# A change to a kernel

A Trainium2 kernel in raw Bass. Each change is traced through the code before it is run; then its result is given, and at the end why.

## The inputs

From the reference program:

~~~python
kernel_name = 'mk_adaln_d1_jaxref_r8_2e1930'
~~~

The reference program's inputs, by name, type and shape:

~~~text
L0_attn_hidden_states: float32 [16, 256, 128]
L0_attn_in_proj_w: float32 [512, 128]
L0_attn_conv_w: float32 [256, 32, 4]
L0_attn_conv_b: float32 [256]
L0_attn_ln_g: float32 [256]
L0_attn_ln_b: float32 [256]
L0_attn_fc_w: float32 [128, 256]
L0_attn_fc_b: float32 [128]
L0_attn_cproj_w: float32 [256, 128]
L0_attn_cproj_b: float32 [256]
L0_attn_out_w: float32 [128, 256]
L0_ffn_slot_query: float32 [1, 16, 128]
L0_ffn_d_Wq: float32 [128, 128]
L0_ffn_d_Wk: float32 [128, 128]
L0_ffn_d_Wv: float32 [128, 128]
L0_ffn_d_Wo: float32 [128, 128]
L0_ffn_d_bq: float32 [128]
L0_ffn_d_bk: float32 [128]
L0_ffn_d_bv: float32 [128]
L0_ffn_d_bo: float32 [128]
L0_ffn_c_Wq: float32 [128, 128]
L0_ffn_c_Wk: float32 [128, 128]
L0_ffn_c_Wv: float32 [128, 128]
L0_ffn_c_Wo: float32 [128, 128]
L0_ffn_c_bq: float32 [128]
L0_ffn_c_bk: float32 [128]
L0_ffn_c_bv: float32 [128]
L0_ffn_c_bo: float32 [128]
L0_ffn_e_ln_g: float32 [16, 128]
L0_ffn_e_ln_b: float32 [16, 128]
L0_ffn_e_W1: float32 [16, 128, 512]
L0_ffn_e_b1: float32 [16, 512]
L0_ffn_e_Wg: float32 [16, 128, 512]
L0_ffn_e_bg: float32 [16, 512]
L0_ffn_e_W2: float32 [16, 512, 128]
L0_ffn_e_b2: float32 [16, 128]
L0_c: float32 [16, 128]
L0_wmod: float32 [128, 768]
~~~

## The kernel

This version passes the check below. Parts that the changes do not touch are left out, as marked.

~~~python
from contextlib import ExitStack
import numpy as np
import concourse.bass as bass
from concourse import mybir
F32 = mybir.dt.float32
ALU = mybir.AluOpType
ACT = mybir.ActivationFunctionType
AX_X = mybir.AxisListType.X
P = 128
D = 128
NS = 16
T = 256
TT = T // P
I = 256
IC = I // P
K = 4
CG = 32
G = I // CG
H = 16
DH = D // H
S = 16
HS = H * S
HC = HS // P
HPC = H // HC
F = 512
FC = F // P
Q = 32
EG = P // Q
NG = S // EG
JC = D // HC
EPS = 1e-5
R8 = float(1.0 / np.sqrt(DH))
def columns(parts):
    at, out = 0, {}
    for name, width in parts:
        out[name] = (at, at + width)
        at += width
    return out, at
SETUP_PARTS, SETUP_W = columns([
# ... lines 40 to 43 left out
LATE_PARTS, LATE_W = columns([
    ("c_wk", D), ("c_wv", D), ("e_g_t", S), ("e_b_t", S), ("e_b2_t", S)])
VEC = {n: i for i, n in enumerate([
    "conv_b0", "conv_b1", "ln_g0", "ln_g1", "ln_b0", "ln_b1", "cproj_b0", "cproj_b1", "fc_b",
    "d_bq", "d_bk", "d_bv", "d_bo", "c_bq", "c_bk", "c_bv", "c_bo"])}
def exists(b):
    return not isinstance(b, int) or 0 <= b < NS
def wait(eng, sem, count):
    if isinstance(count, int):
        count = min(count, NS)
        if count <= 0:
            return
    eng.wait_ge(sem, count)
def wait_alone(eng, sem, count, passed):
    wait(eng, sem, count)
    if not isinstance(count, int):
        eng.sem_inc(passed, 1)
def adaln_block_kernel(nc, x_tok, x_feat, setup_w, conv_w, late_w, e_w1, e_wg, e_w2, e_b1, e_bg, out):
    ctx = ExitStack()
    with ctx:
        def sb(name, *shape):
            return ctx.enter_context(nc.sbuf_tensor(name, [P, *shape], F32))
        def sem(name):
            return ctx.enter_context(nc.semaphore(name))
# ... lines 68 to 77 left out
        def carver(base):
            at = [0]
            def carve(*shape):
                a, b = at[0], at[0] + int(np.prod(shape))
                at[0] = b
                names = " ".join("abc"[:len(shape)])
                return base[:, a:b].rearrange(f"p ({names}) -> p {names}", **dict(zip("abc", shape)))
            return carve
        def part(name):
            a, b = SETUP_PARTS[name]
            return sw[:, a:b]
        def late(name):
            a, b = LATE_PARTS[name]
            return lw[:, a:b]
        def vec(name):
            a = SETUP_PARTS["vec"][0] + VEC[name]
            return sw[:, a:a + 1]
# ... lines 95 to 105 left out
        mod = sb("mod", 6, NS)
        gate_sign = sb("gate_sign", 2, NS)
        gate_bias = sb("gate_bias", 2, NS)
        conv_m = sb("conv_m", IC, K, P)
        conv_bh = sb("conv_bh", IC)
# ... lines 111 to 130 left out
        hn_t = sb("hn_t", K - 1 + T)
        g_tanh = carve(IC, T)
        g_silu2 = carve(IC, T)
# ... lines 134 to 136 left out
        z_tanh = carve(T)
        z_silu2 = carve(T)
        out_g = carve(T)
        x1 = carve(T)
        n2 = carve(TT, D)
        h2_t = carve(T)
        q_t = sb("q_t", NS, T)
        val = sb("val", TT, D)
# ... lines 145 to 160 left out
        ug = conv_bd[:, :, :, :].rearrange("p c k o -> p c (k o)")
        ug_t = conv_m
        ye = sb("ye", 2, D)
        o2_t = sb("o2_t", NS, S)
# ... lines 165 to 174 left out
        mx2 = sb("mx2", TT, H)
        sum2 = sb("sum2", TT, H)
        rsum2 = sb("rsum2", TT, H)
        s2_rows, p2_t = prob, prob_t
        ps = ctx.enter_context(nc.psum_tensor("ps", [P, 8, 512], F32))
        def bank(n, *shape):
            width = int(np.prod(shape))
            v = ps[:, n, 0:width]
            if len(shape) == 2:
                v = v.rearrange("p (a b) -> p a b", a=shape[0])
            return v
        gate_ps = bank(0, IC, T)
        conv_ps = bank(1, IC, T)
        hT_ps = bank(2, TT, I)
        pT_ps = bank(2, TT, HS)
        s_ps = bank(3, HC, T)
        av_ps = bank(3, HPC, S)
        y_ps = bank(4, TT, D)
        out_ps = bank(4, T)
        yT_ps = bank(5, T)
        hn_ps = bank(5, T)
        x1_ps = bank(6, TT, D)
        n2_ps = bank(6, T)
        q_ps = ps[:, 7, 0:T]
        v_ps = ps[:, 7, T:2 * T].rearrange("p (a b) -> p a b", a=TT)
# ... lines 200 to 203 left out
        late_in = sem("late_in")
        expert_in = sem("expert_in")
        zeroed = sem("zeroed")
        (c_tanh_ok, c_ready, conv_m_mm, slot_q_mm, mod_mm, fc_g_ok, fc_mean_mm, slot_bd_ok, key_q_mm, out_m_mm,
         bias_mm, dve_chain) = (sem(n) for n in [
             "c_tanh_ok", "c_ready", "conv_m_mm", "slot_q_mm", "mod_mm", "fc_g_ok", "fc_mean_mm", "slot_bd_ok",
             "key_q_mm", "out_m_mm", "bias_mm", "dve_chain"])
        setup_done_dve = sem("setup_done_dve")
        setup_done_act = sem("setup_done_act")
        pool_ready = sem("pool_ready")
        ev = {n: sem(n) for n in [
            "st1_ok", "mv1_ok", "ve1_ok", "rs1_ok", "n1_ok", "hn_mm", "hn_ok", "gate_mm", "gtanh_ok", "gsilu_ok",
            "conv_mm", "h_ok", "hT_mm", "y_mm", "sth_ok", "mvh_ok", "veh_ok", "rsh_ok", "ys_ok", "yT_mm", "ztanh_ok",
            "zsilu_ok", "out_mm", "outg_ok", "x1_ok", "x1_kept", "x1_mm", "st2_ok", "mv2_ok", "ve2_ok", "rs2_ok", "n2_ok",
            "n2_mm", "h2_ok", "s_mm", "mx_ok", "mxb_ok", "ebias_ok", "exp_ok", "rsum_ok", "prob_ok", "qv_mm", "qv_ok", "pT_mm", "pT_ok",
            "av_mm", "attm_ok", "at_ok"]}
        o_mm, o_ok, oT_mm, e_chain, e_pool, eT_mm, he_ok = (sem(n) for n in [
            "o_mm", "o_ok", "oT_mm", "e_chain", "e_pool", "eT_mm", "he_ok"])
        u_mm, ub_ok, us_ok, ug_ok, ugT_mm, ugT_ok, ye_mm, ye_ok, yeT_mm, o2_ok, k2_mm, k2_ok = (sem(n) for n in [
            "u_mm", "ub_ok", "us_ok", "ug_ok", "ugT_mm", "ugT_ok", "ye_mm", "ye_ok", "yeT_mm", "o2_ok", "k2_mm",
            "k2_ok"])
        f = {n: sem("f_" + n) for n in [
            "k2bd_ok", "qs_ok", "v2bd_ok", "v2w_mm", "v2w_ok", "s2_mm", "mx2_ok", "s2_half", "s2_ok", "e2_half", "e2_ok", "sum2_ok", "rsum2_ok",
            "p2_half", "p2_ok", "p2T_mm", "p2T_ok", "y2_mm", "y2g_ok", "xo_ok"]}
        v2_mm, v2_ok = sem("v2_mm"), sem("v2_ok")
        stored = sem("stored")
        act_passed, dve_passed, pool_passed = sem("act_passed"), sem("dve_passed"), sem("pool_passed")
        block = ctx.enter_context(nc.Block())
        FIRST, LAST = -2, NS + 1
        LOOP = (2, NS - 2)
# ... lines 234 to 236 left out
        def _(sp):
# ... lines 238 to 258 left out
            with sp.Fori(0, NS) as t:
                sp.wait_ge(f["xo_ok"], t + 1)
                sp.dma_start(out[:, bass.ds(t, 1), :], xres[:, bass.ds(t, 1), :]).then_inc(stored, 16)
            sp.wait_ge(stored, 16 * NS)
        EXPERT_LOADS = 16 * (2 * EG + 3 * (S // 4))
        @block.gpsimd
        def _(pool):
# ... lines 266 to 271 left out
            def rsqrt(mv, ve, rs, mv_ok, ve_ok, rs_ok, b):
                wait(pool, mv_ok, b + 1)
                nc.gpsimd.tensor_tensor(ve[:, :], mv[:, :, 1], eps[:, :], ALU.add).then_inc(ve_ok, 1)
                wait(pool, ve_ok, b + 1)
                nc.gpsimd.tensor_tensor(rs[:, :], ve[:, :], half_neg[:, :], ALU.pow).then_inc(rs_ok, 1)
            def slot(t):
                if exists(t):
                    rsqrt(mvh, veh, rsh, ev["mvh_ok"], ev["veh_ok"], ev["rsh_ok"], t)
                if exists(t + 2):
                    rsqrt(mv1, ve1, rs1, ev["mv1_ok"], ev["ve1_ok"], ev["rs1_ok"], t + 2)
                if exists(t):
                    wait_alone(pool, ev["outg_ok"], t + 1, pool_passed)
                    xs = xres[:, bass.ds(t, 1), :].rearrange("p a t -> p (a t)")
                    nc.gpsimd.tensor_tensor(x1[:, :], xs, out_g[:, :], ALU.add).then_inc(ev["x1_ok"], 1)
                    wait_alone(pool, ev["x1_ok"], t + 1, pool_passed)
                    nc.gpsimd.tensor_copy(xs, x1[:, :]).then_inc(ev["x1_kept"], 1)
                if exists(t):
                    rsqrt(mv2, ve2, rs2, ev["mv2_ok"], ev["ve2_ok"], ev["rs2_ok"], t)
# ... lines 290 to 297 left out
            pool.wait_ge(e_chain, 2)
            nc.gpsimd.tensor_tensor(ve3[:, :], mv3[:, :, 1], eps[:, :], ALU.add).then_inc(e_pool, 1)
            pool.wait_ge(e_pool, 1)
            nc.gpsimd.tensor_tensor(rs3[:, :], ve3[:, :], half_neg[:, :], ALU.pow).then_inc(e_pool, 1)
            def keys(t):
                wait_alone(pool, f["s2_mm"], t, pool_passed)
                kb = k2_t[:, bass.ds(t, 1), :].broadcast_to([P, H, S])
                nc.gpsimd.tensor_tensor(k2_bd[:, :, :], kb, mask_j.unsqueeze(2).broadcast_to([P, H, S]),
                                        ALU.mult).then_inc(f["k2bd_ok"], 1)
            def values(t):
                wait_alone(pool, f["v2w_mm"], t, pool_passed)
                vb = v2_t[:, bass.ds(t, 1), :].broadcast_to([P, H, S])
                nc.gpsimd.tensor_tensor(v2t_bd[:, :, :], vb, mask_j.unsqueeze(2).broadcast_to([P, H, S]),
                                        ALU.mult).then_inc(f["v2bd_ok"], 1)
            def residual2(t):
                wait_alone(pool, f["y2g_ok"], t + 1, pool_passed)
                xs = xres[:, bass.ds(t, 1), :].rearrange("p a t -> p (a t)")
                nc.gpsimd.tensor_tensor(xs, xs, y2g[:, :], ALU.add).then_inc(f["xo_ok"], 1)
            def slot2(t):
                if exists(t + 1):
                    keys(t + 1)
                if exists(t):
                    values(t)
                if exists(t - 2):
                    residual2(t - 2)
# ... lines 323 to 332 left out
        def _(act):
            act.wait_ge(setup_in, 16)
            nc.scalar.activation(c_tanh[:, :], part("c_t"), ACT.Tanh, scale=0.5).then_inc(c_tanh_ok, 1)
            for c in range(IC):
                act.wait_ge(conv_m_mm, 1 + c)
                nc.scalar.mul(conv_m[:, c, :, :], bank(1 + c, K, P), 0.5)
            act.wait_ge(key_q_mm, 1)
            nc.scalar.copy(key_q[:, :, :], bank(6, HC, P))
            act.wait_ge(out_m_mm, 1)
            nc.scalar.mul(out_m[:, :], bank(5, D), 0.5).then_inc(setup_done_act, 1)
            act.wait_ge(setup_done_dve, 1)
            def modulated(dst, src, scale_at, shift_at, b):
                return nc.scalar.activation(dst, src, ACT.Identity, bias=mod[:, shift_at, bass.ds(b, 1)],
                                            scale=mod[:, scale_at, bass.ds(b, 1)])
            def slot(t):
                if exists(t):
                    wait(act, ev["rsh_ok"], t + 1)
                    wait(act, ev["y_mm"], t + 1)
                    wait(act, ev["yT_mm"], t)
                    for i in range(TT):
                        ins = nc.scalar.activation(y_s[:, i, :], y_ps[:, i, :], ACT.Identity, scale=rsh[:, i:i + 1])
                    ins.then_inc(ev["ys_ok"], 1)
                if exists(t + 1):
                    wait(act, ev["gate_mm"], t + 2)
                    nc.scalar.activation(g_tanh[:, :, :], gate_ps, ACT.Tanh, scale=0.5).then_inc(ev["gtanh_ok"], 1)
                if exists(t - 1):
                    wait_alone(act, ev["n2_mm"], t, act_passed)
                    modulated(h2_t[:, :], n2_ps, 4, 3, t - 1).then_inc(ev["h2_ok"], 1)
                if exists(t):
                    wait(act, ev["yT_mm"], t + 1)
                    nc.scalar.activation(z[:, :], yT_ps, ACT.Identity, bias=z_bias[:, 0:1])
                    nc.scalar.activation(z_tanh[:, :], yT_ps, ACT.Tanh, bias=z_bias[:, 1:2],
                                         scale=0.5).then_inc(ev["ztanh_ok"], 1)
                if exists(t):
                    wait_alone(act, ev["out_mm"], t + 1, act_passed)
                    nc.scalar.activation(out_g[:, :], out_ps, ACT.Identity, bias=gate_bias[:, 0, bass.ds(t, 1)],
                                         scale=mod[:, 2, bass.ds(t, 1)]).then_inc(ev["outg_ok"], 1)
                if exists(t - 1):
                    wait(act, ev["ebias_ok"], t)
                    for c in range(HC):
                        ins = nc.scalar.activation(prob[:, c, :], s_ps[:, c, :], ACT.Exp, bias=ebias[:, c:c + 1],
                                                   accum_out=psum[:, c:c + 1])
                    ins.then_inc(ev["exp_ok"], 1)
                if exists(t - 1):
                    wait_alone(act, ev["qv_mm"], t, act_passed)
                    nc.scalar.copy(val[:, :, :], v_ps)
                    nc.scalar.activation(q_t[:, bass.ds(t - 1, 1), :].rearrange("p a t -> p (a t)"), q_ps, ACT.Identity,
                                         bias=bq8[:, :], scale=R8).then_inc(ev["qv_ok"], 1)
                if exists(t - 1):
                    wait(act, ev["pT_mm"], t)
                    nc.scalar.copy(prob_t[:, :, :], pT_ps).then_inc(ev["pT_ok"], 1)
                if exists(t + 2):
                    wait_alone(act, ev["hn_mm"], t + 3, act_passed)
                    modulated(hn_t[:, K - 1:K - 1 + T], hn_ps, 1, 0, t + 2).then_inc(ev["hn_ok"], 1)
            for t in range(FIRST, LOOP[0]):
                slot(t)
            with act.Fori(*LOOP) as t:
                slot(t)
            for t in range(LOOP[1], LAST + 1):
                slot(t)
            def silus(g):
                act.wait_ge(ub_ok, 2 * g + 1)
                nc.scalar.activation(us[:, g % 2, :], ub[:, g % 2, :], ACT.Silu)
                act.wait_ge(ub_ok, 2 * g + 2)
                if g >= 2:
                    act.wait_ge(ug_ok, g - 1)
                nc.scalar.activation(gs[:, g % 2, :], gb_[:, g % 2, :], ACT.Silu).then_inc(us_ok, 1)
            def hidden_t(g):
                act.wait_ge(ugT_mm, g + 1)
                if g >= 2:
                    act.wait_ge(ye_mm, g - 1)
                nc.scalar.copy(ug_t[:, g % 2, :, :], bank(2, FC, P)).then_inc(ugT_ok, 1)
            def outputs(g):
                act.wait_ge(ye_mm, g + 1)
                nc.scalar.copy(ye[:, g % 2, :], bank(3, D)).then_inc(ye_ok, 1)
# ... lines 408 to 415 left out
            def queries2(b):
                wait_alone(act, f["s2_mm"], b, act_passed)
                nc.scalar.copy(q_s[:, :], q_t[:, bass.ds(b, 1), :].rearrange("p a t -> p (a t)")
                               ).then_inc(f["qs_ok"], 1)
            def slot2(t):
# ... lines 421 to 435 left out
                if exists(t - 2):
                    wait_alone(act, f["y2_mm"], t - 1, act_passed)
                    wait_alone(act, f["xo_ok"], t - 2, act_passed)
                    nc.scalar.activation(y2g[:, :], bank(4, T), ACT.Identity, bias=gate_bias[:, 1, bass.ds(t - 2, 1)],
                                         scale=mod[:, 5, bass.ds(t - 2, 1)]).then_inc(f["y2g_ok"], 1)
            queries2(0)
            for t in range(0, LOOP2[0]):
# ... lines 443 to 448 left out
        def _(pe):
            def mm(dst, lhs, rhs, first=True, last=True):
                return nc.tensor.matmul(dst, lhs, rhs, start=first, stop=last)
            def flip(dst, src):
                return nc.tensor.transpose(dst, src, ident)
            pe.wait_ge(setup_in, 16)
            mm(bank(7, S), part("d_wq"), part("slot_t")).then_inc(slot_q_mm, 1)
            pe.wait_ge(conv_in, 16 * G)
            for c in range(IC):
                mm(ps[:, 1 + c, :], w_h[:, c, :], conv_bd[:, c, :, :]).then_inc(conv_m_mm, 1)
            pe.wait_ge(c_ready, 1)
            for m in range(6):
                ins = mm(ps[:, 0, m * NS:(m + 1) * NS], wmod[:, m, :], c_silu[:, :])
            ins.then_inc(mod_mm, 1)
            pe.wait_ge(fc_g_ok, 1)
            pe.wait_ge(pool_ready, 1)
            for c in range(IC):
                ins = mm(bank(3, D), means[:, :], fc_g[:, c, :], c == 0, c == IC - 1)
            ins.then_inc(fc_mean_mm, 1)
            pe.wait_ge(slot_bd_ok, 1)
            mm(bank(6, HS), part("d_wk_t"), slot_bd[:, :, :]).then_inc(key_q_mm, 1)
            for c in range(IC):
                ins = mm(bank(5, D), cproj[:, c, :], out_t[:, c, :], c == 0, c == IC - 1)
            ins.then_inc(out_m_mm, 1)
            for c in range(IC):
                mm(ps[:, 4, 0:1], fc_t[:, c, :], vec(f"ln_b{c}"), c == 0, c == IC - 1)
            for c in range(IC):
                mm(ps[:, 4, 1:2], out_t[:, c, :], vec(f"cproj_b{c}"), c == 0, c == IC - 1)
            for c in range(HC):
                mm(ps[:, 4, 2 + c:3 + c], slot_bd[:, c * HPC:(c + 1) * HPC, :], vec("d_bk"))
            mm(ps[:, 4, 4:5], part("d_wo"), vec("d_bv"))
            mm(ps[:, 4, 5:6], part("c_wo"), vec("c_bv")).then_inc(bias_mm, 1)
            pe.wait_ge(setup_done_act, 1)
            pe.wait_ge(setup_done_dve, 1)
            def norm_to_features(b):
                wait(pe, ev["n1_ok"], b + 1)
                wait(pe, ev["ztanh_ok"], b - 1)
                for i in range(TT):
                    ins = flip(hn_ps[:, i * P:(i + 1) * P], n1[:, i, :])
                ins.then_inc(ev["hn_mm"], 1)
            def gate(b):
                wait(pe, ev["hn_ok"], b + 1)
                wait(pe, ev["gsilu_ok"], b)
                for c in range(IC):
                    ins = mm(gate_ps[:, c, :], w_gate[:, c, :], hn_t[:, K - 1:K - 1 + T])
                ins.then_inc(ev["gate_mm"], 1)
            def conv(b, c, taps):
                if c == 0 and taps[0] == 0:
                    wait(pe, ev["h_ok"], b)
                for k in taps:
                    ins = mm(conv_ps[:, c, :], conv_m[:, c, k, :], hn_t[:, k:k + T], k == 0, k == K - 1)
                if c == IC - 1 and taps[-1] == K - 1:
                    ins.then_inc(ev["conv_mm"], 1)
            def inner_product(b):
                wait(pe, ev["h_ok"], b + 1)
                wait(pe, ev["pT_ok"], b - 1)
                for i in range(TT):
                    for c in range(IC):
                        ins = flip(hT_ps[:, i, c * P:(c + 1) * P], h[:, c, i * P:(i + 1) * P])
                ins.then_inc(ev["hT_mm"], 1)
                wait(pe, ev["outg_ok"], b)
                for i in range(TT):
                    for c in range(IC):
                        ins = mm(y_ps[:, i, :], h[:, c, i * P:(i + 1) * P], fc_c[:, c, :], c == 0, c == IC - 1)
                ins.then_inc(ev["y_mm"], 1)
            def inner_to_features(b):
                wait(pe, ev["ys_ok"], b + 1)
                wait(pe, ev["hn_ok"], b + 2)
                for i in range(TT):
                    ins = flip(yT_ps[:, i * P:(i + 1) * P], y_s[:, i, :])
                ins.then_inc(ev["yT_mm"], 1)
            def project_out(b):
                wait(pe, ev["zsilu_ok"], b + 1)
                for c in range(IC):
                    mm(out_ps, out_t[:, c, :], h[:, c, :], c == 0, False)
                mm(out_ps, out_m[:, :], z_silu2[:, :], False, True).then_inc(ev["out_mm"], 1)
            def residual_to_tokens(b):
                wait(pe, ev["x1_ok"], b + 1)
                wait(pe, ev["h2_ok"], b)
                for i in range(TT):
                    ins = flip(x1_ps[:, i, :], x1[:, i * P:(i + 1) * P])
                ins.then_inc(ev["x1_mm"], 1)
            def norm2_to_features(b):
                wait(pe, ev["n2_ok"], b + 1)
                for i in range(TT):
                    ins = flip(n2_ps[:, i * P:(i + 1) * P], n2[:, i, :])
                ins.then_inc(ev["n2_mm"], 1)
            def scores(b):
                wait(pe, ev["h2_ok"], b + 1)
                wait(pe, ev["attm_ok"], b)
                for c in range(HC):
                    ins = mm(s_ps[:, c, :], key_q[:, c, :], h2_t[:, :])
                ins.then_inc(ev["s_mm"], 1)
            def queries_values(b):
                wait(pe, ev["qv_ok"], b)
                mm(q_ps, part("c_wq"), h2_t[:, :])
                for i in range(TT):
                    ins = mm(v_ps[:, i, :], h2_t[:, i * P:(i + 1) * P], part("d_wv"))
                ins.then_inc(ev["qv_mm"], 1)
            def prob_to_tokens(b):
                wait(pe, ev["prob_ok"], b + 1)
                wait(pe, ev["sth_ok"], b + 2)
                for i in range(TT):
                    for c in range(HC):
                        ins = flip(pT_ps[:, i, c * P:(c + 1) * P], prob[:, c, i * P:(i + 1) * P])
                ins.then_inc(ev["pT_mm"], 1)
            def attend(b):
                wait(pe, ev["pT_ok"], b + 1)
                wait(pe, ev["qv_ok"], b + 1)
                for i in range(TT):
                    for c in range(HC):
                        j = slice(c * JC, (c + 1) * JC)
                        ins = mm(av_ps[j], val[:, i, j], prob_t[:, i, c * P:(c + 1) * P], i == 0, i == TT - 1)
                ins.then_inc(ev["av_mm"], 1)
            def slot(t):
                if exists(t):
                    inner_product(t)
                if exists(t + 1):
                    gate(t + 1)
                    conv(t + 1, 0, range(0, K // 2))
                if exists(t - 1):
                    norm2_to_features(t - 1)
                if exists(t):
                    inner_to_features(t)
                if exists(t + 1):
                    conv(t + 1, 0, range(K // 2, K))
                if exists(t - 1):
                    scores(t - 1)
                if exists(t):
                    project_out(t)
                if exists(t - 1):
                    queries_values(t - 1)
                if exists(t + 1):
                    conv(t + 1, 1, range(0, K // 2))
                if exists(t):
                    residual_to_tokens(t)
                if exists(t - 1):
                    prob_to_tokens(t - 1)
                if exists(t + 1):
                    conv(t + 1, 1, range(K // 2, K))
                if exists(t - 1):
                    attend(t - 1)
                if exists(t + 2):
                    norm_to_features(t + 2)
            for t in range(FIRST, LOOP[0]):
                slot(t)
            with pe.Fori(*LOOP) as t:
                slot(t)
            for t in range(LOOP[1], LAST + 1):
                slot(t)
            pe.wait_ge(ev["at_ok"], NS)
            pe.wait_ge(late_in, 16)
            pe.wait_ge(expert_in, EXPERT_LOADS)
            mm(bank(0, NS * S), part("d_wo"), att_t[:, :, :]).then_inc(o_mm, 1)
            pe.wait_ge(o_ok, 1)
            for i in range(2):
# ... lines 605 to 611 left out
            def hidden(g):
                for n, w in ((4, w1), (6, wg)):
                    if g >= 2:
                        pe.wait_ge(ub_ok, 2 * (g - 2) + (1 if n == 4 else 2))
                    for j in range(EG):
                        ins = mm(ps[Q * j:Q * j + Q, n + g % 2, :], he_t[:, EG * g + j, :], w[:, EG * g + j, :])
                    ins.then_inc(u_mm, 1)
            def hidden_to_rows(g):
                pe.wait_ge(ug_ok, g + 1)
                if g >= 1:
                    pe.wait_ge(ugT_ok, g)
                for k in range(FC):
                    ins = flip(ps[:, 2, k * P:(k + 1) * P], ug[:, g % 2, k * P:(k + 1) * P])
                ins.then_inc(ugT_mm, 1)
            def hidden_product(g):
                pe.wait_ge(ugT_ok, g + 1)
                if g >= 1:
                    pe.wait_ge(ye_ok, g)
                for k in range(FC):
                    for j in range(EG):
                        ins = mm(ps[Q * j:Q * j + Q, 3, 0:D], ug_t[:, g % 2, k, Q * j:Q * j + Q],
                                 w2[:, EG * g + j, k, :], k == 0, k == FC - 1)
                ins.then_inc(ye_mm, 1)
            def to_slots(g):
                pe.wait_ge(ye_ok, g + 1)
                if g >= 2:
                    pe.wait_ge(o2_ok, g - 1)
                flip(ps[:, g % 2, 0:P], ye[:, g % 2, :]).then_inc(yeT_mm, 1)
# ... lines 640 to 648 left out
            pe.wait_ge(o2_ok, NG)
            mm(bank(4, NS * S), late("c_wk"), o2_t[:, :, :]).then_inc(k2_mm, 1)
            mm(bank(5, NS * S), late("c_wv"), o2_t[:, :, :]).then_inc(v2_mm, 1)
            pe.wait_ge(v2_ok, 1)
            def scores2(b):
                wait(pe, f["k2bd_ok"], b + 1)
                wait(pe, f["qs_ok"], b + 1)
                wait(pe, f["s2_ok"], b)
                for i in range(TT):
                    ins = mm(ps[:, 0, i * HS:(i + 1) * HS], q_s[:, i * P:(i + 1) * P], k2_bd[:, :, :])
                ins.then_inc(f["s2_mm"], 1)
            def probs2_to_rows(b):
                wait(pe, f["p2_ok"], b + 1)
                wait(pe, f["p2T_ok"], b)
                for c in range(HC):
                    for i in range(TT):
                        ins = flip(ps[:, 1, c * T + i * P:c * T + (i + 1) * P], p2[:, i, c * P:(c + 1) * P])
                ins.then_inc(f["p2T_mm"], 1)
            def values2(b):
                wait(pe, f["v2bd_ok"], b + 1)
                wait(pe, f["v2w_ok"], b)
                for c in range(HC):
                    ins = mm(ps[:, 5, c * D:(c + 1) * D], v2t_bd[:, c * HPC:(c + 1) * HPC, :], part("c_wo"))
                ins.then_inc(f["v2w_mm"], 1)
            def outputs2(b):
                wait(pe, f["p2T_ok"], b + 1)
                wait(pe, f["v2w_ok"], b + 1)
                wait(pe, f["y2g_ok"], b)
                for c in range(HC):
                    ins = mm(bank(4, T), v2w[:, c, :], p2_t[:, c, :], c == 0, c == HC - 1)
                ins.then_inc(f["y2_mm"], 1)
            def slot2(t):
                if exists(t):
                    scores2(t)
                if exists(t - 2):
                    probs2_to_rows(t - 2)
                if exists(t - 1):
                    values2(t - 1)
                if exists(t - 2):
                    outputs2(t - 2)
# ... lines 689 to 695 left out
        def _(dve):
            v = nc.vector
            links = [0]
            def chain(ins):
                links[0] += 1
                ins.then_inc(dve_chain, 1)
                dve.wait_ge(dve_chain, links[0])
            def over_samples(x):
                return x.unsqueeze(1).broadcast_to([P, NS, S])
# ... lines 705 to 709 left out
            chain(v.scalar_tensor_tensor(out=c_silu[:, :], in0=c_tanh[:, :], scalar=1.0, in1=part("c_t"),
                                         op0=ALU.add, op1=ALU.mult))
            v.tensor_scalar(c_silu[:, :], c_silu[:, :], 0.5, None, ALU.mult).then_inc(c_ready, 1)
            dve.wait_ge(slot_q_mm, 1)
            chain(v.tensor_scalar(slot_q[:, :], bank(7, S), vec("d_bq"), R8, ALU.add, ALU.mult))
            v.tensor_tensor(slot_bd[:, :, :], mask_j.unsqueeze(2).broadcast_to([P, H, S]),
                            slot_q[:, :].unsqueeze(1).broadcast_to([P, H, S]), ALU.mult).then_inc(slot_bd_ok, 1)
            v.tensor_scalar(bq8[:, :], vec("c_bq"), R8, None, ALU.mult)
            for c in range(IC):
                v.tensor_scalar(conv_bh[:, c:c + 1], vec(f"conv_b{c}"), 0.5, None, ALU.mult)
            dve.wait_ge(mod_mm, 1)
            chain(v.tensor_copy(mod[:, :, :], bank(0, 6, NS)))
            for m, n in ((2, 0), (5, 1)):
                gate_m, sign = mod[:, m, :], gate_sign[:, n, :]
                chain(v.tensor_scalar(sign, gate_m, -1.0, None, ALU.mult))
                chain(v.tensor_tensor(gate_bias[:, n, :], sign, gate_m, ALU.max))
                chain(v.tensor_scalar(sign, gate_m, 0.0, 2.0, ALU.is_ge, ALU.mult))
                chain(v.tensor_scalar(sign, sign, -1.0, None, ALU.add))
                chain(v.scalar_tensor_tensor(out=gate_m, in0=gate_bias[:, n, :], scalar=0.25, in1=sign,
                                             op0=ALU.max, op1=ALU.mult))
            for m in (1, 4):
                v.tensor_scalar(mod[:, m, :], mod[:, m, :], 1.0, None, ALU.add)
            dve.wait_ge(fc_mean_mm, 1)
            for c in range(IC):
                v.tensor_tensor(fc_c[:, c, :], fc_g[:, c, :], bank(3, D), ALU.subtract)
            dve.wait_ge(bias_mm, 1)
            chain(v.tensor_tensor(z_bias[:, 0:1], ps[:, 4, 0:1], vec("fc_b"), ALU.add))
            v.tensor_scalar(z_bias[:, 1:2], z_bias[:, 0:1], 0.5, None, ALU.mult)
            v.tensor_copy(bias_o[:, 0:1], ps[:, 4, 1:2])
            v.tensor_copy(key_b[:, :], ps[:, 4, 2:4])
            v.tensor_tensor(bias_o[:, 1:2], ps[:, 4, 4:5], vec("d_bo"), ALU.add)
            chain(v.tensor_tensor(bias_o[:, 2:3], ps[:, 4, 5:6], vec("c_bo"), ALU.add))
            v.tensor_scalar(slot_o[:, :], part("slot_t"), bias_o[:, 1:2], None, ALU.add)
            v.tensor_scalar(gate_bias[:, 0, :], mod[:, 2, :], bias_o[:, 0:1], None, ALU.mult)
            v.tensor_scalar(gate_bias[:, 1, :], mod[:, 5, :], bias_o[:, 2:3], None,
                            ALU.mult).then_inc(setup_done_dve, 1)
            def stats(st, mv, srcs, st_ok, mv_ok, b):
                for i in range(TT):
                    ins = v.bn_stats(st[:, i, :], srcs[i])
                ins.then_inc(st_ok, 1)
                wait_alone(dve, st_ok, b + 1, dve_passed)
                for i in range(TT):
                    ins = v.bn_aggr(mv[:, i, :], st[:, i, :])
                ins.then_inc(mv_ok, 1)
            def x_tile(b, i):
                return x_in[:, bass.ds(b, 1), i, :].rearrange("p a d -> p (a d)")
            def slot(t):
                if exists(t - 2):
                    wait(dve, ev["av_mm"], t - 1)
                    v.tensor_tensor(att_m[:, :, :], av_ps, mask_r.unsqueeze(2).broadcast_to([P, HPC, S]),
                                    ALU.mult).then_inc(ev["attm_ok"], 1)
                    wait(dve, ev["attm_ok"], t - 1)
                    v.tensor_reduce(att_t[:, bass.ds(t - 2, 1), :].rearrange("p a s -> p (a s)"),
                                    att_m[:, :, :].rearrange("p h s -> p s h"), AX_X, ALU.add).then_inc(ev["at_ok"], 1)
                if exists(t):
                    wait(dve, ev["hT_mm"], t + 1)
                    stats(sth, mvh, [hT_ps[:, i, :] for i in range(TT)], ev["sth_ok"], ev["mvh_ok"], t)
                if exists(t - 1):
                    wait(dve, ev["rs2_ok"], t)
                    for i in range(TT):
                        ins = v.tensor_scalar(n2[:, i, :], x1_ps[:, i, :], mv2[:, i, 0:1], rs2[:, i:i + 1],
                                              ALU.subtract, ALU.mult)
                    ins.then_inc(ev["n2_ok"], 1)
                if exists(t + 2):
                    stats(st1, mv1, [x_tile(t + 2, i) for i in range(TT)], ev["st1_ok"], ev["mv1_ok"], t + 2)
                if exists(t + 1):
                    wait(dve, ev["gtanh_ok"], t + 2)
                    v.scalar_tensor_tensor(out=g_silu2[:, :, :], in0=g_tanh[:, :, :], scalar=1.0, in1=gate_ps,
                                           op0=ALU.add, op1=ALU.mult).then_inc(ev["gsilu_ok"], 1)
                if exists(t):
                    wait(dve, ev["ztanh_ok"], t + 1)
                    v.scalar_tensor_tensor(out=z_silu2[:, :], in0=z_tanh[:, :], scalar=1.0, in1=z[:, :],
                                           op0=ALU.add, op1=ALU.mult).then_inc(ev["zsilu_ok"], 1)
                if exists(t - 1):
                    wait(dve, ev["s_mm"], t)
                    v.tensor_reduce(mx[:, :], s_ps, AX_X, ALU.max).then_inc(ev["mx_ok"], 1)
                    wait(dve, ev["mx_ok"], t)
                    v.tensor_tensor(mxb[:, :], mx[:, :], key_b[:, :], ALU.add).then_inc(ev["mxb_ok"], 1)
                    wait(dve, ev["mxb_ok"], t)
                    v.tensor_tensor(ebias[:, :], key_b[:, :], mxb[:, :], ALU.subtract).then_inc(ev["ebias_ok"], 1)
                if exists(t + 2):
                    wait(dve, ev["rs1_ok"], t + 3)
                    wait(dve, ev["hn_mm"], t + 2)
                    for i in range(TT):
                        ins = v.tensor_scalar(n1[:, i, :], x_tile(t + 2, i), mv1[:, i, 0:1], rs1[:, i:i + 1],
                                              ALU.subtract, ALU.mult)
                    ins.then_inc(ev["n1_ok"], 1)
                if exists(t - 1):
                    wait(dve, ev["exp_ok"], t)
                    v.reciprocal(rsum[:, :], psum[:, :]).then_inc(ev["rsum_ok"], 1)
                    wait(dve, ev["rsum_ok"], t)
                    for c in range(HC):
                        ins = v.tensor_scalar(prob[:, c, :], prob[:, c, :], rsum[:, c:c + 1], None, ALU.mult)
                    ins.then_inc(ev["prob_ok"], 1)
                if exists(t):
                    wait(dve, ev["x1_mm"], t + 1)
                    stats(st2, mv2, [x1_ps[:, i, :] for i in range(TT)], ev["st2_ok"], ev["mv2_ok"], t)
                if exists(t + 1):
                    wait(dve, ev["conv_mm"], t + 2)
                    wait(dve, ev["gsilu_ok"], t + 2)
                    for c in range(IC):
                        ins = v.scalar_tensor_tensor(out=h[:, c, :], in0=conv_ps[:, c, :], scalar=conv_bh[:, c:c + 1],
                                                     in1=g_silu2[:, c, :], op0=ALU.add, op1=ALU.mult)
                    ins.then_inc(ev["h_ok"], 1)
            dve.wait_ge(x_in_sem[0], 16)
            for t in range(FIRST, LOOP[0]):
                slot(t)
            for s_ in x_in_sem[1:]:
                dve.wait_ge(s_, 16)
            with dve.Fori(*LOOP) as t:
                slot(t)
            for t in range(LOOP[1], LAST + 1):
                slot(t)
            dve.wait_ge(late_in, 16)
            dve.wait_ge(o_mm, 1)
            v.tensor_tensor(o_t[:, :, :], bank(0, NS, S), over_samples(slot_o[:, :]), ALU.add).then_inc(o_ok, 1)
            dve.wait_ge(oT_mm, 1)
            for i in range(2):
# ... lines 828 to 834 left out
            for i in range(2):
                ins = v.tensor_scalar(n3[:, i, :], ps[:, 1, i * P:(i + 1) * P], mv3[:, i, 0:1], rs3[:, i:i + 1],
                                      ALU.subtract, ALU.mult)
            ins.then_inc(e_chain, 1)
            v.tensor_tensor(o_t[:, :, :], o_t[:, :, :], over_samples(late("e_b2_t")), ALU.add)
            dve.wait_ge(eT_mm, 1)
            chain(v.tensor_tensor(ng3[:, :, :], bank(2, NS, S), over_samples(late("e_g_t")), ALU.mult))
            v.tensor_tensor(he_t[:, :, 0:NS].rearrange("p s b -> p b s"), ng3[:, :, :], over_samples(late("e_b_t")),
                            ALU.add).then_inc(he_ok, 1)
            dve.wait_ge(expert_in, EXPERT_LOADS)
            def hidden_biases(g):
                for n, (b, dst) in enumerate(((b1, ub), (bg, gb_))):
                    dve.wait_ge(u_mm, 2 * g + n + 1)
                    if g >= 2:
                        dve.wait_ge(us_ok, g - 1)
                    v.tensor_tensor(dst[:, g % 2, :], ps[:, 4 + 2 * n + g % 2, :], b[:, g, :],
                                    ALU.add).then_inc(ub_ok, 1)
            def gated(g):
                dve.wait_ge(us_ok, g + 1)
                if g >= 2:
                    dve.wait_ge(ugT_mm, g - 1)
                v.tensor_tensor(ug[:, g % 2, :], us[:, g % 2, :], gs[:, g % 2, :], ALU.mult).then_inc(ug_ok, 1)
            def add_to_slots(g):
                dve.wait_ge(yeT_mm, g + 1)
                e = slice(EG * g, EG * (g + 1))
                y = ps[:, g % 2, 0:P].rearrange("p (j q) -> p q j", j=EG)[:, 0:NS, :]
                v.tensor_tensor(o2_t[:, :, e], o_t[:, :, e], y, ALU.add).then_inc(o2_ok, 1)
            for g in range(NG + 3):
                if g < NG:
# ... lines 864 to 868 left out
            dve.wait_ge(k2_mm, 1)
            v.tensor_scalar(k2_t[:, :, :], bank(4, NS, S), vec("c_bk"), None, ALU.add).then_inc(k2_ok, 1)
            dve.wait_ge(v2_mm, 1)
            v.tensor_copy(v2_t[:, :, :], bank(5, NS, S)).then_inc(v2_ok, 1)
            def by_head(x):
                return x.rearrange("p (h s) -> p h s", s=S)
            def slot2(t):
# ... lines 876 to 893 left out
                if exists(t - 1):
                    wait(dve, f["p2T_mm"], t - 1)
                    wait(dve, f["rsum2_ok"], t)
                    for i, half in enumerate(("p2_half", "p2_ok")):
                        v.tensor_tensor(by_head(p2[:, i, :]), by_head(e2[:, i, :]),
                                        rsum2[:, i, :].unsqueeze(2).broadcast_to([P, H, S]),
                                        ALU.mult).then_inc(f[half], 1)
            for t in range(0, LOOP2[0]):
                slot2(t)
# ... lines 903 to 906 left out
def kernel(**inputs):
# ... lines 908 to 910 left out
    def attn(name):
        return a["L0_attn_" + name]
    def ffn(name):
        return a["L0_ffn_" + name]
    def by_rows(w):
        return w.reshape(-1, P, w.shape[-1]).transpose(1, 0, 2).reshape(P, -1)
# ... lines 917 to 949 left out
    args = {k: nc.dram_tensor(k, v.shape, F32, kind="ExternalInput").ap() for k, v in arrays.items()}
    out = nc.dram_tensor("out", (P, NS, T), F32, kind="ExternalOutput").ap()
# ... lines 952 to 955 left out
~~~

## The check

Each version is built for the chip and then run in the instruction-level simulator with its race detector on. The run must end, and the outputs must be finite and agree with the reference within bounds. A version can fail by a data race, a semaphore race, a deadlock, NaN or inf, wrong values, a read of memory that it has not written, or a refusal by the build. The simulator fills memory that was never written with NaN and refuses most reads of bytes that still belong to an earlier tile.

## Change 1, to the kernel above

~~~diff
--- before.py
+++ after.py
@@ -184,7 +184,7 @@
                 v = v.rearrange("p (a b) -> p a b", a=shape[0])
             return v
         gate_ps = bank(0, IC, T)
-        conv_ps = bank(1, IC, T)
+        conv_ps = (bank(1, T), ps[:, 5, T:2 * T])
         hT_ps = bank(2, TT, I)
         pT_ps = bank(2, TT, HS)
         s_ps = bank(3, HC, T)
@@ -213,7 +213,7 @@
         pool_ready = sem("pool_ready")
         ev = {n: sem(n) for n in [
             "st1_ok", "mv1_ok", "ve1_ok", "rs1_ok", "n1_ok", "hn_mm", "hn_ok", "gate_mm", "gtanh_ok", "gsilu_ok",
-            "conv_mm", "h_ok", "hT_mm", "y_mm", "sth_ok", "mvh_ok", "veh_ok", "rsh_ok", "ys_ok", "yT_mm", "ztanh_ok",
+            "conv0_mm", "conv_mm", "h_ok", "hT_mm", "y_mm", "sth_ok", "mvh_ok", "veh_ok", "rsh_ok", "ys_ok", "yT_mm", "ztanh_ok",
             "zsilu_ok", "out_mm", "outg_ok", "x1_ok", "x1_kept", "x1_mm", "st2_ok", "mv2_ok", "ve2_ok", "rs2_ok", "n2_ok",
             "n2_mm", "h2_ok", "s_mm", "mx_ok", "mxb_ok", "ebias_ok", "exp_ok", "rsum_ok", "prob_ok", "qv_mm", "qv_ok", "pT_mm", "pT_ok",
             "av_mm", "attm_ok", "at_ok"]}
@@ -345,6 +345,15 @@
                 return nc.scalar.activation(dst, src, ACT.Identity, bias=mod[:, shift_at, bass.ds(b, 1)],
                                             scale=mod[:, scale_at, bass.ds(b, 1)])
             def slot(t):
+                if exists(t + 1):
+                    wait_alone(act, ev["hn_mm"], t + 2, act_passed)
+                    modulated(hn_t[:, K - 1:K - 1 + T], hn_ps, 1, 0, t + 1).then_inc(ev["hn_ok"], 1)
+                if exists(t + 1):
+                    wait(act, ev["gate_mm"], t + 2)
+                    nc.scalar.activation(g_tanh[:, :, :], gate_ps, ACT.Tanh, scale=0.5).then_inc(ev["gtanh_ok"], 1)
+                if exists(t - 1):
+                    wait_alone(act, ev["n2_mm"], t, act_passed)
+                    modulated(h2_t[:, :], n2_ps, 4, 3, t - 1).then_inc(ev["h2_ok"], 1)
                 if exists(t):
                     wait(act, ev["rsh_ok"], t + 1)
                     wait(act, ev["y_mm"], t + 1)
@@ -352,21 +361,11 @@
                     for i in range(TT):
                         ins = nc.scalar.activation(y_s[:, i, :], y_ps[:, i, :], ACT.Identity, scale=rsh[:, i:i + 1])
                     ins.then_inc(ev["ys_ok"], 1)
-                if exists(t + 1):
-                    wait(act, ev["gate_mm"], t + 2)
-                    nc.scalar.activation(g_tanh[:, :, :], gate_ps, ACT.Tanh, scale=0.5).then_inc(ev["gtanh_ok"], 1)
-                if exists(t - 1):
-                    wait_alone(act, ev["n2_mm"], t, act_passed)
-                    modulated(h2_t[:, :], n2_ps, 4, 3, t - 1).then_inc(ev["h2_ok"], 1)
                 if exists(t):
                     wait(act, ev["yT_mm"], t + 1)
                     nc.scalar.activation(z[:, :], yT_ps, ACT.Identity, bias=z_bias[:, 0:1])
                     nc.scalar.activation(z_tanh[:, :], yT_ps, ACT.Tanh, bias=z_bias[:, 1:2],
                                          scale=0.5).then_inc(ev["ztanh_ok"], 1)
-                if exists(t):
-                    wait_alone(act, ev["out_mm"], t + 1, act_passed)
-                    nc.scalar.activation(out_g[:, :], out_ps, ACT.Identity, bias=gate_bias[:, 0, bass.ds(t, 1)],
-                                         scale=mod[:, 2, bass.ds(t, 1)]).then_inc(ev["outg_ok"], 1)
                 if exists(t - 1):
                     wait(act, ev["ebias_ok"], t)
                     for c in range(HC):
@@ -378,12 +377,13 @@
                     nc.scalar.copy(val[:, :, :], v_ps)
                     nc.scalar.activation(q_t[:, bass.ds(t - 1, 1), :].rearrange("p a t -> p (a t)"), q_ps, ACT.Identity,
                                          bias=bq8[:, :], scale=R8).then_inc(ev["qv_ok"], 1)
+                if exists(t):
+                    wait_alone(act, ev["out_mm"], t + 1, act_passed)
+                    nc.scalar.activation(out_g[:, :], out_ps, ACT.Identity, bias=gate_bias[:, 0, bass.ds(t, 1)],
+                                         scale=mod[:, 2, bass.ds(t, 1)]).then_inc(ev["outg_ok"], 1)
                 if exists(t - 1):
                     wait(act, ev["pT_mm"], t)
                     nc.scalar.copy(prob_t[:, :, :], pT_ps).then_inc(ev["pT_ok"], 1)
-                if exists(t + 2):
-                    wait_alone(act, ev["hn_mm"], t + 3, act_passed)
-                    modulated(hn_t[:, K - 1:K - 1 + T], hn_ps, 1, 0, t + 2).then_inc(ev["hn_ok"], 1)
             for t in range(FIRST, LOOP[0]):
                 slot(t)
             with act.Fori(*LOOP) as t:
@@ -482,7 +482,7 @@
             pe.wait_ge(setup_done_dve, 1)
             def norm_to_features(b):
                 wait(pe, ev["n1_ok"], b + 1)
-                wait(pe, ev["ztanh_ok"], b - 1)
+                wait(pe, ev["h_ok"], b)
                 for i in range(TT):
                     ins = flip(hn_ps[:, i * P:(i + 1) * P], n1[:, i, :])
                 ins.then_inc(ev["hn_mm"], 1)
@@ -496,16 +496,17 @@
                 if c == 0 and taps[0] == 0:
                     wait(pe, ev["h_ok"], b)
                 for k in taps:
-                    ins = mm(conv_ps[:, c, :], conv_m[:, c, k, :], hn_t[:, k:k + T], k == 0, k == K - 1)
-                if c == IC - 1 and taps[-1] == K - 1:
-                    ins.then_inc(ev["conv_mm"], 1)
-            def inner_product(b):
+                    ins = mm(conv_ps[c], conv_m[:, c, k, :], hn_t[:, k:k + T], k == 0, k == K - 1)
+                if taps[-1] == K - 1:
+                    ins.then_inc(ev["conv_mm"] if c == IC - 1 else ev["conv0_mm"], 1)
+            def inner_to_tokens(b):
                 wait(pe, ev["h_ok"], b + 1)
                 wait(pe, ev["pT_ok"], b - 1)
                 for i in range(TT):
                     for c in range(IC):
                         ins = flip(hT_ps[:, i, c * P:(c + 1) * P], h[:, c, i * P:(i + 1) * P])
                 ins.then_inc(ev["hT_mm"], 1)
+            def inner_product(b):
                 wait(pe, ev["outg_ok"], b)
                 for i in range(TT):
                     for c in range(IC):
@@ -562,34 +563,37 @@
                 ins.then_inc(ev["av_mm"], 1)
             def slot(t):
                 if exists(t):
+                    inner_to_tokens(t)
+                if exists(t + 1):
+                    norm_to_features(t + 1)
+                if exists(t):
                     inner_product(t)
                 if exists(t + 1):
                     gate(t + 1)
+                if exists(t - 1):
+                    norm2_to_features(t - 1)
+                if exists(t + 1):
                     conv(t + 1, 0, range(0, K // 2))
                 if exists(t - 1):
-                    norm2_to_features(t - 1)
+                    scores(t - 1)
                 if exists(t):
                     inner_to_features(t)
                 if exists(t + 1):
                     conv(t + 1, 0, range(K // 2, K))
                 if exists(t - 1):
-                    scores(t - 1)
+                    queries_values(t - 1)
                 if exists(t):
                     project_out(t)
                 if exists(t - 1):
-                    queries_values(t - 1)
+                    prob_to_tokens(t - 1)
                 if exists(t + 1):
                     conv(t + 1, 1, range(0, K // 2))
                 if exists(t):
                     residual_to_tokens(t)
-                if exists(t - 1):
-                    prob_to_tokens(t - 1)
                 if exists(t + 1):
                     conv(t + 1, 1, range(K // 2, K))
                 if exists(t - 1):
                     attend(t - 1)
-                if exists(t + 2):
-                    norm_to_features(t + 2)
             for t in range(FIRST, LOOP[0]):
                 slot(t)
             with pe.Fori(*LOOP) as t:
@@ -753,6 +757,9 @@
                 ins.then_inc(mv_ok, 1)
             def x_tile(b, i):
                 return x_in[:, bass.ds(b, 1), i, :].rearrange("p a d -> p (a d)")
+            def convolved(c):
+                return v.scalar_tensor_tensor(out=h[:, c, :], in0=conv_ps[c], scalar=conv_bh[:, c:c + 1],
+                                              in1=g_silu2[:, c, :], op0=ALU.add, op1=ALU.mult)
             def slot(t):
                 if exists(t - 2):
                     wait(dve, ev["av_mm"], t - 1)
@@ -776,10 +783,6 @@
                     wait(dve, ev["gtanh_ok"], t + 2)
                     v.scalar_tensor_tensor(out=g_silu2[:, :, :], in0=g_tanh[:, :, :], scalar=1.0, in1=gate_ps,
                                            op0=ALU.add, op1=ALU.mult).then_inc(ev["gsilu_ok"], 1)
-                if exists(t):
-                    wait(dve, ev["ztanh_ok"], t + 1)
-                    v.scalar_tensor_tensor(out=z_silu2[:, :], in0=z_tanh[:, :], scalar=1.0, in1=z[:, :],
-                                           op0=ALU.add, op1=ALU.mult).then_inc(ev["zsilu_ok"], 1)
                 if exists(t - 1):
                     wait(dve, ev["s_mm"], t)
                     v.tensor_reduce(mx[:, :], s_ps, AX_X, ALU.max).then_inc(ev["mx_ok"], 1)
@@ -787,6 +790,10 @@
                     v.tensor_tensor(mxb[:, :], mx[:, :], key_b[:, :], ALU.add).then_inc(ev["mxb_ok"], 1)
                     wait(dve, ev["mxb_ok"], t)
                     v.tensor_tensor(ebias[:, :], key_b[:, :], mxb[:, :], ALU.subtract).then_inc(ev["ebias_ok"], 1)
+                if exists(t):
+                    wait(dve, ev["ztanh_ok"], t + 1)
+                    v.scalar_tensor_tensor(out=z_silu2[:, :], in0=z_tanh[:, :], scalar=1.0, in1=z[:, :],
+                                           op0=ALU.add, op1=ALU.mult).then_inc(ev["zsilu_ok"], 1)
                 if exists(t + 2):
                     wait(dve, ev["rs1_ok"], t + 3)
                     wait(dve, ev["hn_mm"], t + 2)
@@ -801,16 +808,17 @@
                     for c in range(HC):
                         ins = v.tensor_scalar(prob[:, c, :], prob[:, c, :], rsum[:, c:c + 1], None, ALU.mult)
                     ins.then_inc(ev["prob_ok"], 1)
+                if exists(t + 1):
+                    wait(dve, ev["gsilu_ok"], t + 2)
+                    wait(dve, ev["conv0_mm"], t + 2)
+                    wait(dve, ev["out_mm"], t + 1)
+                    convolved(0)
                 if exists(t):
                     wait(dve, ev["x1_mm"], t + 1)
                     stats(st2, mv2, [x1_ps[:, i, :] for i in range(TT)], ev["st2_ok"], ev["mv2_ok"], t)
                 if exists(t + 1):
                     wait(dve, ev["conv_mm"], t + 2)
-                    wait(dve, ev["gsilu_ok"], t + 2)
-                    for c in range(IC):
-                        ins = v.scalar_tensor_tensor(out=h[:, c, :], in0=conv_ps[:, c, :], scalar=conv_bh[:, c:c + 1],
-                                                     in1=g_silu2[:, c, :], op0=ALU.add, op1=ALU.mult)
-                    ins.then_inc(ev["h_ok"], 1)
+                    convolved(1).then_inc(ev["h_ok"], 1)
             dve.wait_ge(x_in_sem[0], 16)
             for t in range(FIRST, LOOP[0]):
                 slot(t)
~~~

### Trace

1. Hunks in order.
   - `conv_ps` becomes a pair: bank 1 columns 0:256, and bank 5 columns 256:512 (beside `yT_ps` and `hn_ps`, columns 0:256).
   - A new semaphore `conv0_mm`.
   - ACT slot: the `hn_t` step moves from the end (b = t+2) to the start (b = t+1); the gate tanh and `h2_t` come before `y_s`; `out_g` goes after the `val`/`q_t` copies.
   - PE `norm_to_features` waits on `h_ok` ≥ b instead of `ztanh_ok` ≥ b-1.
   - `conv` writes `conv_ps[c]` and increments `conv0_mm` or `conv_mm`.
   - `inner_product` is split into `inner_to_tokens` and `inner_product`.
   - PE slot order changes, with `norm_to_features(t + 1)` second.
   - DVE: `z_silu2` moves behind `ebias`; `convolved(0)` runs before the second stats, `convolved(1)` after.

2. Operands. `bank(1, T)` and `ps[:, 5, T:2 * T]` are [128, 256] fp32, each inside one 2 KiB bank, so the matmul output is legal. `convolved(c)` reads one PSUM tensor and SBUF `g_silu2`, as before. `conv0_mm` is in the `ev` list, so it exists before use. The printed uses of `conv_ps` are all updated.

3. Accumulation in bank 5. The Trainium skill's PSUM page says a first matmul clears written-bits over the whole bank on the quadrants it writes. Could a transpose into bank 5 fall between the halves of `conv(t+1, 1, ...)`? Between them PE issues only `residual_to_tokens(t)`, into bank 6. The clear by tap 0 hits the yT columns, where nothing accumulates. For c = 0 in bank 1, the work between the halves is `scores` (bank 3) and `inner_to_features` (bank 5). Both groups stay intact.

4. Collisions in bank 5, slot t = 5.
   - PE `norm_to_features(6)` writes hn after `h_ok` ≥ 6. That count is `convolved(1)` for sample 5, so DVE has left the bank.
   - The dropped `ztanh_ok` ≥ 5 covered ACT's reads of yT(4). In slot 4, PE passed `project_out(4)`, which waited `zsilu_ok` ≥ 5, itself after `ztanh_ok` ≥ 5. Covered by PE's own order.
   - ACT reads `hn_ps` for 6. PE next writes bank 5 in `inner_to_features(5)`, which waits `hn_ok` ≥ 7.
   - ACT reads yT(5) for `z` and `z_tanh`. PE `conv(6, 1, ...)` comes after `project_out(5)`, with `zsilu_ok` ≥ 6.
   - DVE reads conv 1 after `conv_mm` ≥ 7, and ACT has no bank 5 read until `hn_mm` ≥ 8, which follows `h_ok` ≥ 7.

5. Bank 1. `convolved(0)` in slot 5 waits `conv0_mm` ≥ 7, the end of sample 6's c = 0 group. The next writer, `conv(7, 0, ...)`, waits `h_ok` ≥ 7, incremented by the later `convolved(1)` on the same strict FIFO. While DVE reads bank 1, PE works in banks 5, 6 and 3.

6. Does `convolved(0)` overwrite `h` while sample 5 is still read? Readers are `inner_to_tokens(5)`, `inner_product(5)` and `project_out(5)`. The added `wait(dve, ev["out_mm"], t + 1)` asks for 6, set by the last matmul of `project_out(5)`; matmuls complete in program order. `convolved(1)` waits `conv_mm` ≥ 7, later still on PE. At t = -1 the count is 0 and there is no earlier reader. `g_silu2` is read after `gsilu_ok` ≥ 7.

7. `hn_t` and `n1`. ACT writes `hn_t` for 6 after `hn_mm` ≥ 7; PE's conv of sample 5 and its gate precede that transpose in order. DVE writes `n1` for 7 in slot 5 after `hn_mm` ≥ 7, so PE has read sample 6. PE's transpose of 6 needs `n1_ok` ≥ 7, from DVE slot 4.

8. Banks 2, 3, 4, 6 and 7.
   - Bank 2: `inner_to_tokens(5)` waits `pT_ok` ≥ 4, the copy of sample 3 in ACT slot 4; `prob_to_tokens(4)` waits `sth_ok` ≥ 6.
   - Bank 3: `scores(4)` waits `attm_ok` ≥ 4, DVE's last read of `av_ps`; `attend(4)` needs `pT_ok` ≥ 5, after exp read `s_ps`.
   - Bank 4: `inner_product(5)` waits `outg_ok` ≥ 5; `project_out(5)` follows `ys_ok` through `yT_mm` and `zsilu_ok`.
   - Bank 6: `norm2_to_features(4)` waits `n2_ok` ≥ 5; `residual_to_tokens(5)` waits `h2_ok` ≥ 5.
   - Bank 7: `queries_values(4)` waits `qv_ok` ≥ 4.

9. SBUF reuse under the new ACT order.
   - `h2_t` for 4 is written after `n2_mm` ≥ 5, behind the slot-4 scores and values matmuls.
   - `ebias` for 4 follows `s_mm` ≥ 5, which needs `h2_ok` ≥ 5; ACT's exp of sample 3 precedes that in ACT slot 4.
   - `out_g` for 5 waits `out_mm` ≥ 6; PE had waited `x1_ok` ≥ 5 in `residual_to_tokens(4)`, so Pool's read is over.
   - `rsh`: Pool rewrites it after `mvh_ok` ≥ 6, which needs `hT_mm` ≥ 6; PE had already waited `ys_ok` ≥ 5.
   - `z` is rewritten after `yT_mm` ≥ 6, behind `zsilu_ok` ≥ 5.
   - `g_tanh` is rewritten after `gate_mm` ≥ 7, whose gate waited `gsilu_ok` ≥ 6.

10. Deadlock, first trips. Slot -2: DVE does stats(0) and, after Pool's `rs1_ok` = 1, `n1` for 0; PE and ACT do nothing. Slot -1: PE transposes 0 (`n1_ok` 1), ACT makes `hn_ok` 1, PE runs gate(0) and all conv(0) taps. DVE does stats(1), waits `gtanh_ok` 1 and makes `gsilu_ok` 1. It then writes `n1` for 1 after `hn_mm` 1, waits `conv0_mm` 1 and `conv_mm` 1, and sets `h_ok` 1. Slot 0: PE gets `h_ok` 1 and `n1_ok` 2. All advance.

11. Middle trip, t = 5. `hn_mm` 7 → `hn_ok` 7 → `gate_mm` 7 → `gtanh_ok` 7. DVE has given `attm_ok` 4, `sth_ok` 6 and `n2_ok` 5 before its gate step. PE norm2 → ACT `h2_ok` 5 → `s_mm` 5 → DVE `ebias_ok` 5. ACT `ys_ok` 6 needs only `rsh_ok` 6 and `y_mm` 6; then `yT_mm` 6, `ztanh_ok` 6, DVE `zsilu_ok` 6, `out_mm` 6. Could PE's `prob_to_tokens(4)`, now before the residual, close a circle? It needs `prob_ok` 5, from exp after `ztanh`, and from DVE's `n1` step, which needs Pool's `rs1_ok` 8. Pool issues that before its wait on `outg_ok` 6. No link leads back to the residual. ACT then copies qv, writes `out_g`, Pool makes `x1_ok` 6, PE makes `x1_mm` 6 and `conv_mm` 7, and DVE sets `h_ok` 7.

12. Last trips. At t = 14, ACT takes `hn_mm` 16 and DVE does `h` for 15; `convolved(0)` waits `out_mm` 15. At t = 15 both are skipped; `inner_to_features(15)` has its `hn_ok` wait clamped to 16, which was reached. At t = 16 the attention of 15 runs, and at t = 17 DVE sets `at_ok` 16. Each moved `hn` step counts exactly 16. Later bank 5 users come after PE's `at_ok` wait.

13. Semaphore ordering. `conv0_mm` has one incrementer, PE, and one waiter, DVE, with rising counts. ACT instructions with a loop-held address that were behind `wait_alone` still have it directly before them. The left-out kernel and slot2 lines decide none of these orders.

14. Weighing. No fault was found. The riskiest new access is DVE's early `h[:, 0]` write, closed by `wait(dve, ev["out_mm"], t + 1)`. Next is sharing bank 5, closed by `wait(pe, ev["h_ok"], b)` and the `zsilu_ok` wait ahead of `conv(t + 1, 1, ...)`. The forecast is a pass.

Verdict before the run: it passes the check (chance of passing: 91 in 100).

### Result

The version passed the check.

## Why change 1 passed

A near version failed with a data race:

~~~text
PsumBankConflict: PSUM bank conflict (core 0): DVE READ(ps) and the earlier PE WRITE(ps) both use PSUM bank 1, partitions 0-31, and nothing orders them: the earlier instruction is PE instruction #34 and engine DVE is only synchronized with PE instructions through #30.
Prior Instruction I-665 :  PE Matmult out=[dt.float32@ps_set+768:[[4096, 128], [1, 256]]] in=[dt.float32@hn_t_set+3:[[259, 128], [1, 256]], dt.float32@conv_m_set+896:[[1024, 128], [1, 128]]] start_tensor_calc=False stop_tensor_calc=True tile_size=(128, 128) tile_position=(0, 0)  update:S[conv_mm]++1
[cut]
~~~

From that version to this one (the hunks that bear on the fault; 5 others are left out):

~~~diff
--- before.py
+++ after.py
@@ -185,5 +185,5 @@
             return v
         gate_ps = bank(0, IC, T)
-        conv_ps = bank(1, IC, T)
+        conv_ps = (bank(1, T), ps[:, 5, T:2 * T])
         hT_ps = bank(2, TT, I)
         pT_ps = bank(2, TT, HS)
@@ -483,5 +483,5 @@
             def norm_to_features(b):
                 wait(pe, ev["n1_ok"], b + 1)
-                wait(pe, ev["ztanh_ok"], b - 1)
+                wait(pe, ev["h_ok"], b)
                 for i in range(TT):
                     ins = flip(hn_ps[:, i * P:(i + 1) * P], n1[:, i, :])
@@ -497,8 +497,8 @@
                     wait(pe, ev["h_ok"], b)
                 for k in taps:
-                    ins = mm(conv_ps[:, c, :], conv_m[:, c, k, :], hn_t[:, k:k + T], k == 0, k == K - 1)
+                    ins = mm(conv_ps[c], conv_m[:, c, k, :], hn_t[:, k:k + T], k == 0, k == K - 1)
                 if taps[-1] == K - 1:
                     ins.then_inc(ev["conv_mm"] if c == IC - 1 else ev["conv0_mm"], 1)
-            def inner_product(b):
+            def inner_to_tokens(b):
                 wait(pe, ev["h_ok"], b + 1)
                 wait(pe, ev["pT_ok"], b - 1)
@@ -756,5 +759,5 @@
                 return x_in[:, bass.ds(b, 1), i, :].rearrange("p a d -> p (a d)")
             def convolved(c):
-                return v.scalar_tensor_tensor(out=h[:, c, :], in0=conv_ps[:, c, :], scalar=conv_bh[:, c:c + 1],
+                return v.scalar_tensor_tensor(out=h[:, c, :], in0=conv_ps[c], scalar=conv_bh[:, c:c + 1],
                                               in1=g_silu2[:, c, :], op0=ALU.add, op1=ALU.mult)
             def slot(t):
~~~

The early `convolved(0)` is where this could break. It waits for `gsilu_ok`, `conv0_mm` and `out_mm`, none of which covers the second half's taps, so PE may be running `conv(t + 1, 1, ...)` while DVE reads the first half.

In the near version `conv_ps = bank(1, IC, T)` kept both halves in bank 1. The message shows this: the PE write at `ps_set+768` is bank 1, columns 256 on, and carries `conv_mm`. DVE is synchronized only through PE #30, while the write is #34. Four taps per half make #30 likely the matmul that carries `conv0_mm`, in the first slot with a convolution. The columns are disjoint, but the rule goes by bank and partitions. It comes from the message and from the Trainium skill's PSUM page, which reports collisions at disjoint columns too.

Here `conv_ps = (bank(1, T), ps[:, 5, T:2 * T])` sends those writes to bank 5. The new sharing there is ordered. `wait(pe, ev["h_ok"], b)` holds the next `hn_ps` write until DVE has read the second half. `wait(pe, ev["zsilu_ok"], b + 1)` in `project_out` puts ACT's `yT_ps` reads before the second half's taps. `wait(pe, ev["hn_ok"], b + 2)` covers ACT's `hn_ps` read. Bank 1 is not rewritten before `h_ok`.

The trace in hindsight. The forecast was right. Step 5 decided it, with step 4 for the shared bank 5. Step 5, "PE works in banks 5, 6 and 3": bank 2 belongs too, since `prob_to_tokens` can run once `prob_ok` is given, just before `convolved(0)`; bank 1 stays free. Step 11, "`ys_ok` 6 needs only `rsh_ok` 6 and `y_mm` 6": ACT also waits `yT_mm` ≥ 5, met in slot 4, so no cycle forms. Step 13, "still have it directly before them": the `val` copy stands between `wait_alone` and the `q_t` activation. The result settles, for the simulator, the doubts on bank 5, the early `h` write and deadlock; the chip was not run.

To carry over. When a consumer is released after the first half of a PSUM result, check that the second half's writer is in another bank or at least in other 32-partition quadrants, because disjoint columns do not help; then check every engine's accesses in the bank that now holds it.
